# Double-buffered input staging for the bf16 three-way split, with the scratch stores moved to the scalar engine's queue and the sync engine's refill order rearranged

A Trainium2 kernel in raw Bass, reviewed for correctness before it was run.

## The reference

~~~python
import numpy as np
import jax
import jax.numpy as jnp
def _softmax(x, axis=-1):
    return jax.nn.softmax(x, axis=axis)
def _gelu(x):
    return jax.nn.gelu(x, approximate=True)
def _silu(x):
    return jax.nn.silu(x)
def _sigmoid(x):
    return jax.nn.sigmoid(x)
def _layernorm(x, axis=-1, eps=1e-05):
    m = jnp.mean(x, axis=axis, keepdims=True)
    v = jnp.var(x, axis=axis, keepdims=True)
    return (x - m) / jnp.sqrt(v + eps)
def _scatter_add(tgt, idx, src, axis=0):
    return tgt.at[idx].add(src)
def _segment_sum(src, seg, n):
    return jax.ops.segment_sum(src, seg, n)
kernel_name = 'mk_rec_standalone_d1_rec_r8_f6c60e'
def setup_inputs(seed: int=0):
    np.random.seed(seed)
    _w = jnp.asarray
    def _rec_inputs():
        import jax
        import jax.numpy as jnp
        _rk = jax.random.key(seed)
        r_x = -0.000520686 + 1.00062 * jax.random.normal(jax.random.fold_in(_rk, 1), (512, 32, 32), jnp.float32)
        return r_x
    r_x = _rec_inputs()
    def _L0_rec_setup():
        import jax, jax.numpy as jnp
        import numpy as np
        def _cin(x, Ws, bs):
            B, F, D = x.shape
            h = x
            directs = []
            n_layers = len(Ws)
            for i, (W, b) in enumerate(zip(Ws, bs)):
                O = W.shape[0]
                H = h.shape[1]
                z = jnp.einsum('bhd,bmd,ohm->bod', h, x, W.reshape(O, H, F))
                z = jax.nn.relu(z + b[None, :, None])
                if i < n_layers - 1:
                    half = O // 2
                    h, direct = (z[:, :half, :], z[:, half:, :])
                else:
                    direct = z
                directs.append(direct)
            out = jnp.concatenate(directs, axis=1)
            return jnp.sum(out, axis=-1)
        key = jax.random.key(seed)
        ks = jax.random.split(key, 4)
        B, F, D = (256, 32, 32)
        x = jax.random.normal(ks[0], (B, F, D), dtype=jnp.float32)
        W0 = jax.random.normal(ks[1], (128, 32 * F), dtype=jnp.float32) * 0.05
        W1 = jax.random.normal(ks[2], (128, 64 * F), dtype=jnp.float32) * 0.05
        W2 = jax.random.normal(ks[3], (1, 64 * F), dtype=jnp.float32) * 0.05
        return {'x': x, 'W0': W0, 'b0': jnp.zeros((128,), jnp.float32), 'W1': W1, 'b1': jnp.zeros((128,), jnp.float32), 'W2': W2, 'b2': jnp.zeros((1,), jnp.float32)}
    _L0_rec_all = _L0_rec_setup()
    _L0_rec_in = {k: v for k, v in _L0_rec_all.items() if k in ('W0', 'b0', 'W1', 'b1', 'W2', 'b2')}
    del _L0_rec_all
    return {'r_x': r_x, 'L0_rec_W0': _L0_rec_in['W0'], 'L0_rec_b0': _L0_rec_in['b0'], 'L0_rec_W1': _L0_rec_in['W1'], 'L0_rec_b1': _L0_rec_in['b1'], 'L0_rec_W2': _L0_rec_in['W2'], 'L0_rec_b2': _L0_rec_in['b2']}
def reference(r_x, L0_rec_W0, L0_rec_b0, L0_rec_W1, L0_rec_b1, L0_rec_W2, L0_rec_b2):
    import jax
    import jax.numpy as jnp
    def _L0_rec_ref(x, W0, b0, W1, b1, W2, b2):
        import jax, jax.numpy as jnp
        import numpy as np
        def _cin(x, Ws, bs):
            B, F, D = x.shape
            h = x
            directs = []
            n_layers = len(Ws)
            for i, (W, b) in enumerate(zip(Ws, bs)):
                O = W.shape[0]
                H = h.shape[1]
                z = jnp.einsum('bhd,bmd,ohm->bod', h, x, W.reshape(O, H, F))
                z = jax.nn.relu(z + b[None, :, None])
                if i < n_layers - 1:
                    half = O // 2
                    h, direct = (z[:, :half, :], z[:, half:, :])
                else:
                    direct = z
                directs.append(direct)
            out = jnp.concatenate(directs, axis=1)
            return jnp.sum(out, axis=-1)
        return _cin(x, (W0, W1, W2), (b0, b1, b2))
    y = _L0_rec_ref(r_x, L0_rec_W0, L0_rec_b0, L0_rec_W1, L0_rec_b1, L0_rec_W2, L0_rec_b2)
    return y
_drawn_inputs = setup_inputs
def setup_inputs(seed=0):
    import zlib
    import numpy as np
    out = dict(_drawn_inputs(seed))
    spreads = {'L0_rec_b0': (0.0, 0.1), 'L0_rec_b1': (0.0, 0.1)}
    factors = {}
    for name, (base, spread) in spreads.items():
        noise = np.random.default_rng([zlib.crc32(name.encode()), seed]).standard_normal(out[name].shape)
        drawn = base * np.exp(spread * noise) if base else spread * noise
        out[name] = jnp.asarray(drawn.astype(out[name].dtype))
    for name, factor in factors.items():
        out[name] = (out[name] * factor).astype(out[name].dtype)
    return out
~~~

## The kernel before

This version passed the check below.

~~~python
from contextlib import ExitStack
import concourse.bass as bass
from concourse import mybir
F32 = mybir.dt.float32
F32R = mybir.dt.float32r
BF16 = mybir.dt.bfloat16
ALU = mybir.AluOpType
ACT = mybir.ActivationFunctionType
AX_X = mybir.AxisListType.X
P = 128
FIELDS = 32
D = 32
CHUNK = 512
PAIR = 2 * CHUNK
HALF = 64
T0 = 5
T1 = 16
SLOTS = T0 + T1
SYM_ROWS = 16 * FIELDS + FIELDS // 2
PARTS = 3
RING = 7
AHEAD = 4
GROUP = 4
LO_ON_VECTOR = (4, 6, 8, 10, 12, 14, 16, 18)
LO_LAG = 2
B_PAIR = PAIR // D
LAYER2_TILE = 3
BLOCKS = PAIR // P
Q = PAIR // 4
STACKED = T0 - 1
PARTS_AT = {T0 + 5 * g + 2 * step: (step, g + 1) for g in range(3) for step in range(PARTS)}
CUTS = {T0 + 5 * g + 2 * step + 1: (step, g + 1) for g in range(3) for step in range(PARTS - 1)}
def count_lo(k, on_vector, first=0):
    return sum((s in LO_ON_VECTOR) == on_vector for s in range(first, k + 1))
class Slot:
    def __init__(self, i, k, last=False):
        first = T0 if last else 0
        self.k, self.i = k, i
        self.layer1 = k >= T0
        self.pair = i if self.layer1 else i + 1
        self.tile = k - T0 if self.layer1 else k
        self.before = T0 + SLOTS * i + (k - first)
        self.done = self.before + 1
        self.ring = (T0 + (SLOTS * i if last else 0) + k - first) % RING
        if self.layer1 and self.tile < 2:
            self.spread_free = None if isinstance(i, int) and i == 0 else self.before - 1 - (T0 - first)
        else:
            self.spread_free = self.before - 1
        self.on_vector = k in LO_ON_VECTOR
        self.stacked = k == STACKED
        self.lo = (count_lo(T0 - 1, self.on_vector) + count_lo(SLOTS - 1, self.on_vector) * i
                   + count_lo(k, self.on_vector, first))
class FirstSlot(Slot):
    def __init__(self, k):
        self.k, self.layer1, self.pair, self.tile = k, False, 0, k
        self.before, self.done = k, k + 1
        self.ring = k % RING
        self.on_vector = k in LO_ON_VECTOR
        self.stacked = k == STACKED
        self.lo = count_lo(k, self.on_vector)
def cin_kernel(nc, x, x_wrapped, x_cols, w0_straight, w0_mirrored, b0, w1, b1, w2, b2, sel, ident, pick_b, out):
    n_cols = x.shape[1]
    pairs = n_cols // PAIR
    last = pairs - 1
    q_cols = n_cols // 4
    group_cols = GROUP * Q
    samples = n_cols // D
    with ExitStack() as ctx:
        def sb(name, shape, dt=F32):
            return ctx.enter_context(nc.sbuf_tensor(name, shape, dt))
        def psum(name, shape):
            return ctx.enter_context(nc.psum_tensor(name, shape, F32))
        def sem(name):
            return ctx.enter_context(nc.semaphore(name))
        w0a = sb("w0a", [P, T0, P])
        w0b = sb("w0b", [P, T0, P])
        w1s = sb("w1s", [P, T1, P])
        w0_hi = sb("w0_hi", [P, T0, P], F32R)
        w0_lo = sb("w0_lo", [P, STACKED, P], F32R)
        w1_hi = sb("w1_hi", [P, T1, P], F32R)
        w1_lo = sb("w1_lo", [P, T1, P], F32R)
        w2s = sb("w2s", [HALF, FIELDS])
        b0s = sb("b0s", [P, 1])
        b1s = sb("b1s", [P, 1])
        b2s = sb("b2s", [P, 1])
        sels = sb("sels", [PARTS * FIELDS, T1, P], BF16)
        idents = sb("idents", [P, P])
        pick_bs = sb("pick_bs", [P, 4])
        xq = sb("xq", [P, group_cols])
        xq_parts = sb("xq_parts", [P, PARTS, group_cols], BF16)
        xp = sb("xp", [PARTS * FIELDS, PAIR], BF16)
        x4 = sb("x4", [P, PAIR])
        x_shifted = sb("x_shifted", [P, T0, PAIR])
        xt = sb("xt", [P, n_cols // P * FIELDS])
        prod = sb("prod", [P, RING, PAIR])
        hi = sb("hi", [P, RING, PAIR], F32R)
        lo = sb("lo", [P, RING, PAIR], F32R)
        h1 = sb("h1", [P, PAIR])
        h2 = sb("h2", [HALF, PAIR])
        direct = sb("direct", [P, PAIR])
        sums = sb("sums", [P, samples + B_PAIR])
        v = sb("v", [P, BLOCKS * FIELDS])
        z2_in = sb("z2_in", [P, BLOCKS * pairs])
        z2 = sb("z2", [P, BLOCKS * pairs])
        res = sb("res", [P, 4, P + 1])
        xe = psum("xe", [P, 2, 2, CHUNK])
        acc0 = psum("acc0", [P, 2, CHUNK])
        acc1 = psum("acc1", [P, 2, CHUNK])
        parts_dram = nc.dram_tensor("parts_scratch", (P, PARTS, q_cols), BF16, kind="Internal").ap()
        x_shifted_zeroed = sem("x_shifted_zeroed")
        w0_loaded = sem("w0_loaded")
        w1_loaded = sem("w1_loaded")
        small_loaded = sem("small_loaded")
        final_loaded = sem("final_loaded")
        w0_summed = sem("w0_summed")
        w_hi_ready = sem("w_hi_ready")
        w_lo_ready = sem("w_lo_ready")
        xq_loaded = sem("xq_loaded")
        part_ready = sem("part_ready")
        rest_ready = sem("rest_ready")
        parts_stored = sem("parts_stored")
        xp_loaded = sem("xp_loaded")
        layer0_loaded = sem("layer0_loaded")
        xt_loaded = sem("xt_loaded")
        xe_ready = sem("xe_ready")
        prod_ready = sem("prod_ready")
        hi_ready = sem("hi_ready")
        lo_vector_ready = sem("lo_vector_ready")
        lo_pool_ready = sem("lo_pool_ready")
        slot_done = sem("slot_done")
        h1_ready = sem("h1_ready")
        direct0_ready = sem("direct0_ready")
        direct1_ready = sem("direct1_ready")
        h2_ready = sem("h2_ready")
        direct_summed = sem("direct_summed")
        u_ready = sem("u_ready")
        v_ready = sem("v_ready")
        z2_summed = sem("z2_summed")
        z2_ready = sem("z2_ready")
        turned = sem("turned")
        z2_final = sem("z2_final")
        res_ready = sem("res_ready")
        stored = sem("stored")
        block = ctx.enter_context(nc.Block())
        x_q = x.rearrange("m (q j i) -> j m q i", j=4, i=Q)
        parts_q = parts_dram.rearrange("(j m) r n -> r m j n", j=4)
        n_groups = pairs // GROUP
        layer0_dmas = 4 + 4 + 3
        @block.sync
        def _(sp):
            def load_xq(g):
                if g:
                    sp.wait_ge(part_ready, PARTS * g)
                for j in range(4):
                    sp.dma_start(xq[j * FIELDS:(j + 1) * FIELDS, :].rearrange("p (q i) -> p q i", i=Q),
                                 x_q[j][:, g * GROUP:(g + 1) * GROUP, :]).then_inc(xq_loaded, 16)
            def store_parts(g):
                sp.wait_ge(part_ready, PARTS * (g + 1))
                sp.dma_start(parts_dram[:, :, g * group_cols:(g + 1) * group_cols], xq_parts[:, :, :]).then_inc(parts_stored, 16)
            def load_parts(q):
                for r in range(PARTS):
                    sp.dma_start(xp[r * FIELDS:(r + 1) * FIELDS, :].rearrange("p (j i) -> p j i", i=Q),
                                 parts_q[r][:, :, bass.ds(q * Q, Q)]).then_inc(xp_loaded, 16)
            def load_layer0(q):
                cols = bass.ds(q * PAIR, PAIR)
                for j in range(4):
                    rows = slice(j * FIELDS, (j + 1) * FIELDS)
                    sp.dma_start(x4[rows, :], x[:, cols]).then_inc(layer0_loaded, 16)
                    for_tiles = bass.AP(x_wrapped.tensor, j * n_cols, [[n_cols, FIELDS], [4 * n_cols, STACKED], [1, n_cols]])
                    sp.dma_start(x_shifted[rows, 0:STACKED, :], for_tiles[:, :, cols]).then_inc(layer0_loaded, 16)
                    if j < 3:
                        rest = slice(j * FIELDS, j * FIELDS + FIELDS // 2)
                        sp.dma_start(x_shifted[rest, STACKED, :], x[FIELDS // 2:, cols]).then_inc(layer0_loaded, 16)
            sp.wait_ge(x_shifted_zeroed, 1)
            load_layer0(0)
            sp.dma_start(w0a[:, :, :], w0_straight).then_inc(w0_loaded, 16)
            sp.dma_start(w0b[:, :, :], w0_mirrored).then_inc(w0_loaded, 16)
            load_xq(0)
            sp.dma_start(w1s[:, :, :], w1).then_inc(w1_loaded, 16)
            sp.dma_start(b0s[:, :], b0).then_inc(small_loaded, 16)
            sp.dma_start(b1s[:, :], b1).then_inc(small_loaded, 16)
            sp.dma_start(w2s[:, :], w2.rearrange("a (h m) -> (a h) m", m=FIELDS)).then_inc(small_loaded, 16)
            sp.dma_start(b2s[:, :], b2).then_inc(small_loaded, 16)
            sp.dma_start(sels[:, :, :], sel).then_inc(small_loaded, 16)
            store_parts(0)
            sp.wait_ge(parts_stored, 16)
            load_parts(0)
            sp.wait_ge(prod_ready, T0)
            load_layer0(1)
            for g in range(1, n_groups):
                load_xq(g)
                if g == 1:
                    sp.dma_start(xt[:, :], x_cols).then_inc(xt_loaded, 16)
                    sp.dma_start(idents[:, :], ident).then_inc(final_loaded, 16)
                    sp.dma_start(pick_bs[:, :], pick_b).then_inc(final_loaded, 16)
                store_parts(g)
            sp.wait_ge(parts_stored, 16 * n_groups)
            with sp.Fori(2, pairs) as q:
                sp.wait_ge(xe_ready, T1 * (q - 1))
                load_parts(q - 1)
                sp.wait_ge(prod_ready, T0 + SLOTS * (q - 2) + T0)
                load_layer0(q)
            sp.wait_ge(xe_ready, T1 * last)
            load_parts(last)
            sp.wait_ge(res_ready, 9)
            sp.dma_start(out.rearrange("(q r) c -> q r c", r=4), res[:, :, :]).then_inc(stored, 16)
            sp.wait_ge(stored, 16)
        @block.tensor
        def _(pe):
            def spread(slot):
                if slot.tile == 0:
                    pe.wait_ge(xp_loaded, 16 * PARTS * (slot.pair + 1))
                if slot.spread_free is not None:
                    pe.wait_ge(prod_ready, slot.spread_free)
                for c in range(2):
                    mm = pe.matmul(xe[:, slot.tile % 2, c, :], sels[:, slot.tile, :], xp[:, c * CHUNK:(c + 1) * CHUNK],
                                   start=True, stop=True)
                mm.then_inc(xe_ready, 1)
            def contract(slot, c):
                acc = acc1 if slot.layer1 else acc0
                w_hi, w_lo, tiles = (w1_hi, w1_lo, T1) if slot.layer1 else (w0_hi, w0_lo, T0)
                cols = slice(c * CHUNK, (c + 1) * CHUNK)
                if c == 0:
                    pe.wait_ge(hi_ready, slot.done)
                    if slot.stacked:
                        pe.wait_ge(lo_vector_ready if slot.on_vector else lo_pool_ready, slot.lo)
                first, final = slot.tile == 0, slot.tile == tiles - 1
                if slot.stacked:
                    mm = pe.matmul(acc[:, c, :], w_hi[:, slot.tile, :], hi[:, slot.ring, cols], start=False, stop=True)
                    if c == 1:
                        mm.then_inc(slot_done, 1)
                    return
                pe.matmul(acc[:, c, :], w_hi[:, slot.tile, :], hi[:, slot.ring, cols], start=first, stop=False)
                pe.matmul(acc[:, c, :], w_lo[:, slot.tile, :], hi[:, slot.ring, cols], start=False, stop=False)
                if c == 0:
                    pe.wait_ge(lo_vector_ready if slot.on_vector else lo_pool_ready, slot.lo)
                mm = pe.matmul(acc[:, c, :], w_hi[:, slot.tile, :], lo[:, slot.ring, cols], start=False, stop=final)
                if c == 1:
                    mm.then_inc(slot_done, 1)
            def layer2(i, place, free):
                pe.wait_ge(prod_ready, free)
                pe.wait_ge(h2_ready, i + 1)
                for a in range(BLOCKS):
                    mm = pe.matmul(xe[:, place, 0, a * FIELDS:(a + 1) * FIELDS], h2[:, a * P:(a + 1) * P], w2s[:, :],
                                   start=True, stop=True)
                mm.then_inc(u_ready, 1)
            def body(i, is_first=False, is_last=False, before_last=False):
                first_k = T0 if is_last else 0
                slots = [Slot(i, k, is_last) for k in range(first_k, SLOTS)]
                after = [] if is_last else [Slot(i + 1, k, before_last) for k in range(T0 if before_last else 0, SLOTS)]
                ahead = slots[AHEAD:] + after[:AHEAD]
                for n, slot in enumerate(slots):
                    if slot.k == 0:
                        pe.wait_ge(h1_ready, 2 * (i + 1))
                        pe.wait_ge(direct0_ready, i + 1)
                    if slot.k == T0 and not is_first:
                        pe.wait_ge(direct1_ready, i)
                        pe.wait_ge(h2_ready, i)
                    if n < len(ahead) and ahead[n].layer1:
                        if slot.layer1 and slot.tile == LAYER2_TILE + 1 and not is_first:
                            pe.wait_ge(v_ready, i)
                        spread(ahead[n])
                    for c in range(2):
                        contract(slot, c)
                    if slot.layer1 and slot.tile == LAYER2_TILE and not is_first:
                        layer2(i - 1, (slot.tile + 1 + AHEAD) % 2, slot.done + AHEAD - 1)
            pe.wait_ge(w_hi_ready, 1)
            pe.wait_ge(w_lo_ready, 2)
            opening = [FirstSlot(k) for k in range(T0)]
            for slot in opening:
                for c in range(2):
                    contract(slot, c)
            pe.wait_ge(w_hi_ready, 2)
            pe.wait_ge(w_lo_ready, 3)
            pe.wait_ge(small_loaded, 16 * 5)
            body(0, is_first=True)
            with pe.Fori(1, last - 1) as i:
                body(i)
            body(last - 1, before_last=True)
            body(last, is_last=True)
            layer2(last, 0, T0 + SLOTS * last + T1)
            pe.wait_ge(final_loaded, 32)
            pe.wait_ge(direct_summed, pairs + 1)
            for r in range(4):
                if r >= 2:
                    pe.wait_ge(res_ready, 2 * (r - 1))
                for half in range(2):
                    rows = slice(half * HALF, (half + 1) * HALF)
                    start = half * B_PAIR + r
                    mm = pe.transpose((acc0, acc1)[half][:, r % 2, 0:HALF],
                                      sums[rows, start:start + samples - 3:4], idents[rows, rows])
                mm.then_inc(turned, 1)
            pe.wait_ge(z2_ready, 1)
            pe.matmul(xe[:, 1, 0, 0:4], z2[:, :], pick_bs[:, :], start=True, stop=True).then_inc(z2_final, 1)
        @block.vector
        def _(dve):
            dve.memset(x_shifted[:, STACKED, :], 0.0).then_inc(x_shifted_zeroed, 1)
            def cut(step, g):
                dve.wait_ge(part_ready, PARTS * g + step + 1)
                dve.tensor_tensor(xq[:, :], xq[:, :], xq_parts[:, step, :], ALU.subtract).then_inc(rest_ready, 1)
            dve.wait_ge(w0_loaded, 32)
            dve.tensor_tensor(w0a[:, :, :], w0a[:, :, :], w0b[:, :, :], ALU.add).then_inc(w0_summed, 1)
            dve.wait_ge(w_hi_ready, 1)
            dve.tensor_tensor(w0_lo[:, :, :], w0a[:, 0:STACKED, :], w0_hi[:, 0:STACKED, :].bitcast(F32), ALU.subtract).then_inc(w_lo_ready, 1)
            mid = slice(FIELDS, 2 * FIELDS)
            dve.tensor_tensor(w0_hi[mid, STACKED, :], w0a[mid, STACKED, :], w0_hi[mid, STACKED, :].bitcast(F32),
                              ALU.subtract).then_inc(w_lo_ready, 1)
            def multiply(slot):
                if not isinstance(slot.done, int) or slot.done > RING:
                    dve.wait_ge(slot_done, slot.done - RING)
                if slot.layer1:
                    dve.wait_ge(xe_ready, T1 * slot.pair + slot.tile + 1)
                    spread = xe[:, slot.tile % 2, :, :].rearrange("p c n -> p (c n)")
                    dve.tensor_tensor(prod[:, slot.ring, :], spread, h1[:, :], ALU.mult).then_inc(prod_ready, 1)
                else:
                    dve.tensor_tensor(prod[:, slot.ring, :], x_shifted[:, slot.tile, :], x4[:, :],
                                      ALU.mult).then_inc(prod_ready, 1)
            def make_lo(slot):
                dve.wait_ge(hi_ready, slot.done)
                rows = slice(2 * FIELDS, 3 * FIELDS) if slot.stacked else slice(0, P)
                to = hi if slot.stacked else lo
                dve.tensor_tensor(to[rows, slot.ring, :], prod[rows, slot.ring, :], hi[rows, slot.ring, :].bitcast(F32),
                                  ALU.subtract).then_inc(lo_vector_ready, 1)
            def slots_of(slots, after):
                for n, slot in enumerate(slots):
                    multiply(slot)
                    if n >= LO_LAG and slots[n - LO_LAG].on_vector:
                        make_lo(slots[n - LO_LAG])
                    after(slot)
                for slot in slots[-LO_LAG:]:
                    if slot.on_vector:
                        make_lo(slot)
            def sum_direct(i, rows):
                dve.tensor_reduce(sums[rows, bass.ds(i * B_PAIR, B_PAIR)],
                                  direct[rows, :].rearrange("p (b d) -> p b d", d=D), AX_X, ALU.add).then_inc(direct_summed, 1)
            def layer2(i, place):
                dve.wait_ge(u_ready, i + 1)
                dve.tensor_tensor(v[:, :], xe[:, place, 0, 0:BLOCKS * FIELDS],
                                  xt[:, bass.ds(i * (BLOCKS * FIELDS), BLOCKS * FIELDS)], ALU.mult).then_inc(v_ready, 1)
                dve.wait_ge(v_ready, i + 1)
                dve.tensor_reduce(z2_in[:, bass.ds(i * BLOCKS, BLOCKS)], v[:, :].rearrange("p (a m) -> p a m", m=FIELDS),
                                  AX_X, ALU.add).then_inc(z2_summed, 1)
            def body(i, is_first=False, is_last=False):
                def after(slot):
                    if slot.k == T0 - 1:
                        dve.wait_ge(h1_ready, 2 * (i + 1))
                    if is_first and slot.k in CUTS:
                        cut(*CUTS[slot.k])
                    if slot.layer1 and slot.tile == LAYER2_TILE + AHEAD:
                        dve.wait_ge(direct0_ready, i + 1)
                        if not is_first:
                            dve.wait_ge(direct1_ready, i)
                        sum_direct(i, slice(0, HALF) if is_first else slice(0, P))
                        if not is_first:
                            layer2(i - 1, (slot.tile + 1) % 2)
                if is_last:
                    dve.wait_ge(h1_ready, 2 * (i + 1))
                else:
                    dve.wait_ge(layer0_loaded, 16 * layer0_dmas * (i + 2))
                slots_of([Slot(i, k, is_last) for k in range(T0 if is_last else 0, SLOTS)], after)
            dve.wait_ge(layer0_loaded, 16 * layer0_dmas)
            slots_of([FirstSlot(k) for k in range(T0)], lambda slot: None)
            cut(0, 0)
            dve.wait_ge(w_hi_ready, 2)
            dve.tensor_tensor(w1_lo[:, :, :], w1s[:, :, :], w1_hi[:, :, :].bitcast(F32), ALU.subtract).then_inc(w_lo_ready, 1)
            cut(1, 0)
            body(0, is_first=True)
            dve.wait_ge(xt_loaded, 16)
            with dve.Fori(1, last) as i:
                body(i)
            body(last, is_last=True)
            dve.wait_ge(direct1_ready, pairs)
            sum_direct(pairs, slice(HALF, P))
            layer2(last, 0)
            for r in range(4):
                dve.wait_ge(turned, r + 1)
                for half, acc in enumerate((acc0, acc1)):
                    dve.tensor_copy(res[:, r, half * HALF:(half + 1) * HALF], acc[:, r % 2, 0:HALF]).then_inc(res_ready, 1)
            dve.wait_ge(z2_final, 1)
            dve.tensor_copy(res[:, :, P:P + 1], xe[:, 1, 0, 0:4].rearrange("p (r a) -> p r a", a=1)).then_inc(res_ready, 1)
        @block.gpsimd
        def _(pool):
            def slots_of(slots):
                for slot in slots:
                    if not slot.on_vector:
                        pool.wait_ge(hi_ready, slot.done)
                        pool.tensor_tensor(lo[:, slot.ring, :], prod[:, slot.ring, :], hi[:, slot.ring, :].bitcast(F32),
                                           ALU.subtract).then_inc(lo_pool_ready, 1)
            slots_of([FirstSlot(k) for k in range(T0)])
            with pool.Fori(0, last) as i:
                slots_of([Slot(i, k) for k in range(SLOTS)])
            slots_of([Slot(last, k, True) for k in range(T0, SLOTS)])
        @block.scalar
        def _(act):
            def part(step, g):
                if step:
                    act.wait_ge(rest_ready, step + 2 * g)
                else:
                    act.wait_ge(xq_loaded, 64 * (g + 1))
                    if g:
                        act.wait_ge(parts_stored, 16 * g)
                act.activation(xq_parts[:, step, :], xq[:, :], ACT.Copy).then_inc(part_ready, 1)
            act.wait_ge(w0_summed, 1)
            act.activation(w0_hi[:, :, :], w0a[:, :, :], ACT.Copy).then_inc(w_hi_ready, 1)
            def make_hi(slot):
                act.wait_ge(prod_ready, slot.done)
                act.activation(hi[:, slot.ring, :], prod[:, slot.ring, :], ACT.Copy).then_inc(hi_ready, 1)
            def leave_layer0(i, done, is_first=False):
                act.wait_ge(slot_done, done)
                if not is_first:
                    act.wait_ge(prod_ready, T0 + SLOTS * i)
                for half in range(2):
                    act.activation(h1[half * HALF:(half + 1) * HALF, :],
                                   acc0[0:HALF, :, :].rearrange("p c n -> p (c n)"), ACT.Relu,
                                   bias=b0s[0:HALF, :]).then_inc(h1_ready, 1)
                if not is_first:
                    act.wait_ge(direct_summed, i)
                act.activation(direct[0:HALF, :], acc0[HALF:P, :, :].rearrange("p c n -> p (c n)"), ACT.Relu,
                               bias=b0s[HALF:P, :]).then_inc(direct0_ready, 1)
            def leave_layer1(i, done):
                act.wait_ge(slot_done, done)
                act.wait_ge(direct_summed, i + 1)
                act.activation(h2[:, :], acc1[0:HALF, :, :].rearrange("p c n -> p (c n)"), ACT.Relu,
                               bias=b1s[0:HALF, :]).then_inc(h2_ready, 1)
                act.activation(direct[HALF:P, :], acc1[HALF:P, :, :].rearrange("p c n -> p (c n)"), ACT.Relu,
                               bias=b1s[HALF:P, :]).then_inc(direct1_ready, 1)
            def body(i, is_first=False, is_last=False):
                leave_layer0(i, T0 if is_first else T0 + SLOTS * (i - 1) + T0, is_first)
                for slot in [Slot(i, k, is_last) for k in range(T0 if is_last else 0, SLOTS)]:
                    make_hi(slot)
                    if not is_first and slot.k == (T0 if is_last else T0 - 2):
                        leave_layer1(i - 1, T0 + SLOTS * i)
                    if is_first and slot.k in PARTS_AT:
                        part(*PARTS_AT[slot.k])
            for k in range(T0):
                make_hi(FirstSlot(k))
                if k == 1:
                    part(0, 0)
            act.wait_ge(w1_loaded, 16)
            act.activation(w1_hi[:, :, :], w1s[:, :, :], ACT.Copy).then_inc(w_hi_ready, 1)
            part(1, 0)
            part(2, 0)
            act.wait_ge(small_loaded, 16 * 5)
            body(0, is_first=True)
            with act.Fori(1, last) as i:
                body(i)
            body(last, is_last=True)
            leave_layer1(last, T0 + SLOTS * last + T1)
            act.wait_ge(z2_summed, pairs)
            act.activation(z2[:, :], z2_in[:, :], ACT.Relu, bias=b2s[:, :]).then_inc(z2_ready, 1)
def kernel(r_x, L0_rec_W0, L0_rec_b0, L0_rec_W1, L0_rec_b1, L0_rec_W2, L0_rec_b2):
    import numpy as np
    import ml_dtypes
    import concourse.bacc as bacc
    from concourse.bass_utils import run_bass_kernel_spmd
    samples, fields, d = r_x.shape
    x = np.ascontiguousarray(np.asarray(r_x).transpose(1, 0, 2)).reshape(fields, samples * d)
    x_cols = np.ascontiguousarray(x.reshape(fields, -1, P).transpose(2, 1, 0)).reshape(P, -1)
    w0 = np.asarray(L0_rec_W0).reshape(P, fields, fields)
    straight = np.zeros((P, T0, P), w0.dtype)
    mirrored = np.zeros((P, T0, P), w0.dtype)
    for s in range(17):
        m = np.arange(fields if s < 16 else fields // 2)
        for copy in range(3 if s == 16 else 1):
            rows = (s % 4 + copy) * fields + m
            straight[rows, s // 4] = w0[:, m, (m + s) % fields].T
            if s:
                mirrored[rows, s // 4] = w0[:, (m + s) % fields, m].T
    w1 = np.asarray(L0_rec_W1).reshape(P, HALF, T1, 2).transpose(3, 1, 2, 0)
    w1 = np.ascontiguousarray(w1).reshape(P, T1, P)
    sel = np.zeros((PARTS, fields, T1, P), np.float32)
    for t in range(T1):
        for half in range(2):
            sel[:, 2 * t + half, t, half * HALF:(half + 1) * HALF] = 1
    sel = sel.reshape(PARTS * fields, T1, P).astype(ml_dtypes.bfloat16)
    ident = np.eye(P, dtype=np.float32)
    pick_b = np.repeat(np.eye(4, dtype=np.float32), d, axis=0)
    arrays = {
        "x": x, "x_wrapped": np.concatenate([x, x[:fields // 2]]), "x_cols": x_cols, "w0_straight": straight, "w0_mirrored": mirrored,
        "b0": np.asarray(L0_rec_b0).reshape(P, 1), "w1": w1, "b1": np.asarray(L0_rec_b1).reshape(P, 1),
        "w2": np.asarray(L0_rec_W2), "b2": np.ascontiguousarray(np.broadcast_to(np.asarray(L0_rec_b2).reshape(1, 1), (P, 1))),
        "sel": sel, "ident": ident, "pick_b": pick_b,
    }
    nc = bacc.Bacc("TRN2", target_bir_lowering=False, num_devices=1)
    ins = {n: nc.dram_tensor(f"in_{n}", v.shape, mybir.dt.from_np(v.dtype), kind="ExternalInput").ap()
           for n, v in arrays.items()}
    out = nc.dram_tensor("out_0", (samples, P + 1), F32, kind="ExternalOutput").ap()
    cin_kernel(nc, *ins.values(), out)
    r = run_bass_kernel_spmd(nc, [{f"in_{n}": v for n, v in arrays.items()}], core_ids=[0])
    return r.results[0]["out_0"]
~~~

## The change

The change takes the splitting of x into three bf16 parts off the critical path of the sync queue. `xq` becomes a two-slot buffer, so the next column group can be fetched while the current one is being split. The scalar engine, which produces the parts, now also issues their stores to the DRAM scratch. The sync engine can therefore prefetch groups 1 and 2 back to back, and it refills layer 0 of pair 2 and the parts of pair 1 before all stores have finished.

~~~diff
--- before.py
+++ after.py
@@ -85,9 +85,9 @@
         b2s = sb("b2s", [P, 1])
         sels = sb("sels", [PARTS * FIELDS, T1, P], BF16)
         idents = sb("idents", [P, P])
         pick_bs = sb("pick_bs", [P, 4])
-        xq = sb("xq", [P, group_cols])
+        xq = sb("xq", [P, 2, group_cols])
         xq_parts = sb("xq_parts", [P, PARTS, group_cols], BF16)
         xp = sb("xp", [PARTS * FIELDS, PAIR], BF16)
         x4 = sb("x4", [P, PAIR])
         x_shifted = sb("x_shifted", [P, T0, PAIR])
@@ -148,16 +148,13 @@
         layer0_dmas = 4 + 4 + 3
         @block.sync
         def _(sp):
             def load_xq(g):
-                if g:
-                    sp.wait_ge(part_ready, PARTS * g)
+                if g >= 2:
+                    sp.wait_ge(part_ready, PARTS * (g - 1))
                 for j in range(4):
-                    sp.dma_start(xq[j * FIELDS:(j + 1) * FIELDS, :].rearrange("p (q i) -> p q i", i=Q),
+                    sp.dma_start(xq[j * FIELDS:(j + 1) * FIELDS, g % 2, :].rearrange("p (q i) -> p q i", i=Q),
                                  x_q[j][:, g * GROUP:(g + 1) * GROUP, :]).then_inc(xq_loaded, 16)
-            def store_parts(g):
-                sp.wait_ge(part_ready, PARTS * (g + 1))
-                sp.dma_start(parts_dram[:, :, g * group_cols:(g + 1) * group_cols], xq_parts[:, :, :]).then_inc(parts_stored, 16)
             def load_parts(q):
                 for r in range(PARTS):
                     sp.dma_start(xp[r * FIELDS:(r + 1) * FIELDS, :].rearrange("p (j i) -> p j i", i=Q),
                                  parts_q[r][:, :, bass.ds(q * Q, Q)]).then_inc(xp_loaded, 16)
@@ -181,26 +178,27 @@
             sp.dma_start(b1s[:, :], b1).then_inc(small_loaded, 16)
             sp.dma_start(w2s[:, :], w2.rearrange("a (h m) -> (a h) m", m=FIELDS)).then_inc(small_loaded, 16)
             sp.dma_start(b2s[:, :], b2).then_inc(small_loaded, 16)
             sp.dma_start(sels[:, :, :], sel).then_inc(small_loaded, 16)
-            store_parts(0)
             sp.wait_ge(parts_stored, 16)
             load_parts(0)
             sp.wait_ge(prod_ready, T0)
             load_layer0(1)
-            for g in range(1, n_groups):
-                load_xq(g)
-                if g == 1:
-                    sp.dma_start(xt[:, :], x_cols).then_inc(xt_loaded, 16)
-                    sp.dma_start(idents[:, :], ident).then_inc(final_loaded, 16)
-                    sp.dma_start(pick_bs[:, :], pick_b).then_inc(final_loaded, 16)
-                store_parts(g)
-            sp.wait_ge(parts_stored, 16 * n_groups)
-            with sp.Fori(2, pairs) as q:
+            load_xq(1)
+            load_xq(2)
+            sp.dma_start(xt[:, :], x_cols).then_inc(xt_loaded, 16)
+            sp.dma_start(idents[:, :], ident).then_inc(final_loaded, 16)
+            sp.dma_start(pick_bs[:, :], pick_b).then_inc(final_loaded, 16)
+            load_xq(3)
+            def refill(q):
+                sp.wait_ge(prod_ready, T0 + SLOTS * (q - 2) + T0)
+                load_layer0(q)
                 sp.wait_ge(xe_ready, T1 * (q - 1))
                 load_parts(q - 1)
-                sp.wait_ge(prod_ready, T0 + SLOTS * (q - 2) + T0)
-                load_layer0(q)
+            refill(2)
+            sp.wait_ge(parts_stored, 16 * n_groups)
+            with sp.Fori(3, pairs) as q:
+                refill(q)
             sp.wait_ge(xe_ready, T1 * last)
             load_parts(last)
             sp.wait_ge(res_ready, 9)
             sp.dma_start(out.rearrange("(q r) c -> q r c", r=4), res[:, :, :]).then_inc(stored, 16)
@@ -296,9 +294,9 @@
         def _(dve):
             dve.memset(x_shifted[:, STACKED, :], 0.0).then_inc(x_shifted_zeroed, 1)
             def cut(step, g):
                 dve.wait_ge(part_ready, PARTS * g + step + 1)
-                dve.tensor_tensor(xq[:, :], xq[:, :], xq_parts[:, step, :], ALU.subtract).then_inc(rest_ready, 1)
+                dve.tensor_tensor(xq[:, g % 2, :], xq[:, g % 2, :], xq_parts[:, step, :], ALU.subtract).then_inc(rest_ready, 1)
             dve.wait_ge(w0_loaded, 32)
             dve.tensor_tensor(w0a[:, :, :], w0a[:, :, :], w0b[:, :, :], ALU.add).then_inc(w0_summed, 1)
             dve.wait_ge(w_hi_ready, 1)
             dve.tensor_tensor(w0_lo[:, :, :], w0a[:, 0:STACKED, :], w0_hi[:, 0:STACKED, :].bitcast(F32), ALU.subtract).then_inc(w_lo_ready, 1)
@@ -398,9 +396,12 @@
                 else:
                     act.wait_ge(xq_loaded, 64 * (g + 1))
                     if g:
                         act.wait_ge(parts_stored, 16 * g)
-                act.activation(xq_parts[:, step, :], xq[:, :], ACT.Copy).then_inc(part_ready, 1)
+                act.activation(xq_parts[:, step, :], xq[:, g % 2, :], ACT.Copy).then_inc(part_ready, 1)
+            def store_parts(g):
+                act.wait_ge(part_ready, PARTS * (g + 1))
+                act.dma_start(parts_dram[:, :, g * group_cols:(g + 1) * group_cols], xq_parts[:, :, :]).then_inc(parts_stored, 16)
             act.wait_ge(w0_summed, 1)
             act.activation(w0_hi[:, :, :], w0a[:, :, :], ACT.Copy).then_inc(w_hi_ready, 1)
             def make_hi(slot):
                 act.wait_ge(prod_ready, slot.done)
@@ -429,8 +430,10 @@
                 for slot in [Slot(i, k, is_last) for k in range(T0 if is_last else 0, SLOTS)]:
                     make_hi(slot)
                     if not is_first and slot.k == (T0 if is_last else T0 - 2):
                         leave_layer1(i - 1, T0 + SLOTS * i)
+                    if is_first and slot.k - 1 in PARTS_AT and PARTS_AT[slot.k - 1][0] == PARTS - 1:
+                        store_parts(PARTS_AT[slot.k - 1][1])
                     if is_first and slot.k in PARTS_AT:
                         part(*PARTS_AT[slot.k])
             for k in range(T0):
                 make_hi(FirstSlot(k))
@@ -439,8 +442,9 @@
             act.wait_ge(w1_loaded, 16)
             act.activation(w1_hi[:, :, :], w1s[:, :, :], ACT.Copy).then_inc(w_hi_ready, 1)
             part(1, 0)
             part(2, 0)
+            store_parts(0)
             act.wait_ge(small_loaded, 16 * 5)
             body(0, is_first=True)
             with act.Fori(1, last) as i:
                 body(i)
~~~

## The check

The check is the build for the chip, then a run in the instruction-level simulator with its race detector on. The run must end, and the outputs must be finite and agree with the reference within bounds. The ways it can end:

A. it passes
B. a data race: two accesses to the same memory (SBUF, PSUM or DRAM) that nothing orders, a PSUM bank conflict among them
C. a semaphore race: a wait that different increments can meet, or an increment or clear that is not ordered with a wait and can change what the wait sees
D. deadlock or hang: instructions wait on each other for ever, whether the build finds the cycle, the simulator stops, or the run times out
E. NaN or inf turns up in an output or on the way
F. wrong values: finite, but they differ from the reference by more than the check allows
G. a read of memory that was never written or still holds another tile's data, or an access out of bounds
H. the build refuses the kernel: no space, an operand or instruction that the hardware rules do not allow, or a check of the builder such as low-precision accumulation
I. the chip stops the program with an error

## The review, before the run

**Sizes.** The input has 16384 columns, so `pairs` = 16, `n_groups` = 4, `group_cols` = 1024 and `q_cols` = 4096. `xq` grows from 4 KiB to 8 KiB per partition. The SBUF tensors sum to about 201,000 bytes per partition, against about 208 KiB (212,992) usable. PSUM is untouched.

**`xq` slots, reuse.** Group g uses slot `g % 2` in the load, in `cut` and in `part`.
- `load_xq(2)` overwrites slot 0 after `part_ready` >= 3, so after `part(2, 0)`, which itself follows `cut(1, 0)` through `rest_ready`. Safe.
- `load_xq(3)` overwrites slot 1 after `part_ready` >= 6. Safe.
- `load_xq(1)` writes a fresh slot. Safe.

**`xq_loaded`, the least trusted place.** Each group adds 4 × 16 = 64, all on one semaphore. The reader is `act.wait_ge(xq_loaded, 64 * (g + 1))`.

Before the change, `load_xq(g)` waited for `PARTS * g` parts. ACT had therefore already seen 64·g before the next group's loads were issued, and only one group was ever in flight.

Now SP runs `load_xq(1)` and `load_xq(2)` in succession. The second one's only guard is `part_ready` >= 3. That value was already implied by the earlier `sp.wait_ge(parts_stored, 16)`, because store 0 waits for three parts. Nothing makes SP wait for group 1 to land.

From a value of 64, eight DMAs worth 128 increments are therefore outstanding together. ACT's group 1 wait needs 128, which is any 64 of those. Group 2 completions can fill the count while part of `xq[:, 1, :]` is still in flight.

The same happens one step later. `load_xq(3)` needs only `part_ready` >= 6, which proves 128 and not 192. Group 3 increments can help meet the group 2 wait for 192.

Sharing the SP queue does not repair this. The Trainium skill's page "DMA: Bandwidth & Descriptors" says completion is not FIFO per issuing engine. It names two in-flight DMAs counted on one semaphore as a hazard and asks for one semaphore per in-flight slot. The second buffer slot came without a second semaphore.

**Other DMA counts.**
- `layer0_loaded`: 11 DMAs per pair. `load_layer0(q)` follows a `prod_ready` value that implies the previous 176·q was waited for. Safe.
- `xp_loaded`: `load_parts(q-1)` follows `xe_ready` 16(q-1), so the previous load was consumed. Safe.
- `small_loaded`, `w0_loaded` and `final_loaded` are waited for at their totals. Safe.

**`parts_stored` and `xq_parts`.** ACT now issues the store after `part_ready` >= 3(g+1). `part(0, g)` waits for `parts_stored` >= 16·g, so only one store is in flight and the overwrite is ordered. `PARTS_AT` puts step 2 at slots 9, 14 and 19, so the stores come at slots 10, 15 and 20, each before the next `part`. Safe.

**DRAM scratch.** `load_parts(1)` in `refill(2)` may overlap store 3. It reads columns 256..511, while that store writes columns 3072..4095. Group 0 was already waited for at 16. Pairs 4 and later are loaded only after `parts_stored` reaches 64. Safe unless strided ranges are compared by their bounding box.

**Progress.** `load_xq(3)` needs group 1 split at ACT slot 9 of body 0. That needs layer 0 of pair 1 and the parts of pair 0, both issued earlier. Layer 0 of pair 2 is issued before SP waits for `parts_stored` >= 64, and store 3 depends on body 0 and on loads issued earlier. In the loop, each refill waits on body q-2, whose inputs came from earlier refills. No cycle found.

**Numerics and shapes.** The arithmetic is unchanged. `xq[rows, g % 2, :]` is still a [32, 1024] view before `rearrange`. No new uninitialised read appears if loads finish in order.

The remaining doubt is whether the detector treats loads on one queue as completing in order. No earlier line of this kernel relies on that.

Chances: A 0.14, B 0.08, C 0.71, D 0.02, E 0.01, F 0.01, G 0.01, H 0.02, I 0.00.
Forecast: C

## The result

The version failed with a semaphore race.

~~~text
SemaphoreRace: Activation (I-1763) waits for semaphore $108 xq_loaded >= 128, which can be met by SP (I-92) (incremented it to 80), SP (I-93) (incremented it to 96), SP (I-94) (incremented it to 112), SP (I-95) (incremented it to 128) and also by SP (I-97) (incremented it to 144), SP (I-98) (incremented it to 160), SP (I-99) (incremented it to 176), SP (I-100) (incremented it to 192): on hardware the wait may pass after either.
~~~

## The repair

A later version passed the same check. Against the failing version:

~~~diff
--- before.py
+++ after.py
@@ -21,10 +21,10 @@
 RING = 7
 AHEAD = 4
 GROUP = 4
-LO_ON_VECTOR = (4, 6, 8, 10, 12, 14, 16, 18)
+LO_ON_VECTOR = (1, 4, 7, 9, 14, 16, 19)
 LO_LAG = 2
 B_PAIR = PAIR // D
-LAYER2_TILE = 3
+LAYER2_TILE = 5
 BLOCKS = PAIR // P
 Q = PAIR // 4
 STACKED = T0 - 1
@@ -115,7 +115,7 @@
         w0_summed = sem("w0_summed")
         w_hi_ready = sem("w_hi_ready")
         w_lo_ready = sem("w_lo_ready")
-        xq_loaded = sem("xq_loaded")
+        xq_loaded = [sem(f"xq_loaded{place}") for place in range(2)]
         part_ready = sem("part_ready")
         rest_ready = sem("rest_ready")
         parts_stored = sem("parts_stored")
@@ -153,7 +153,7 @@
                     sp.wait_ge(part_ready, PARTS * (g - 1))
                 for j in range(4):
                     sp.dma_start(xq[j * FIELDS:(j + 1) * FIELDS, g % 2, :].rearrange("p (q i) -> p q i", i=Q),
-                                 x_q[j][:, g * GROUP:(g + 1) * GROUP, :]).then_inc(xq_loaded, 16)
+                                 x_q[j][:, g * GROUP:(g + 1) * GROUP, :]).then_inc(xq_loaded[g % 2], 16)
             def load_parts(q):
                 for r in range(PARTS):
                     sp.dma_start(xp[r * FIELDS:(r + 1) * FIELDS, :].rearrange("p (j i) -> p j i", i=Q),
@@ -394,7 +394,7 @@
                 if step:
                     act.wait_ge(rest_ready, step + 2 * g)
                 else:
-                    act.wait_ge(xq_loaded, 64 * (g + 1))
+                    act.wait_ge(xq_loaded[g % 2], 64 * (g // 2 + 1))
                     if g:
                         act.wait_ge(parts_stored, 16 * g)
                 act.activation(xq_parts[:, step, :], xq[:, g % 2, :], ACT.Copy).then_inc(part_ready, 1)
~~~

## Which parts matter

Each of these was run through the same check:

- only the part of the repair at lines 24 to 27 (from `LO_ON_VECTOR = (4, 6, 8, 10, 12, 14, 16, 18)`) of the failing version: failed with a semaphore race, as before
- the repair without its part at lines 24 to 27 (from `LO_ON_VECTOR = (4, 6, 8, 10, 12, 14, 16, 18)`) of the failing version: passed the check

## Why

**The fault.** One semaphore counts the loads of both slots of the new two-slot buffer. Every load of every group ends in `.then_inc(xq_loaded, 16)`, and the scalar engine waits with `act.wait_ge(xq_loaded, 64 * (g + 1))`.

**Before the change.** `load_xq(g)` waited for `part_ready` to reach `PARTS * g`. That value implies that ACT had passed its wait for 64·g. Only one group of four DMAs was in flight at a time, so each count had one meaning.

**After the change.** The guard became `if g >= 2:` with `PARTS * (g - 1)`, and SP issues `load_xq(1)` and `load_xq(2)` one after the other. Group 1 has no wait of its own. Group 2 waits for `part_ready` >= 3, which shows that group 0 has been split. SP's earlier `sp.wait_ge(parts_stored, 16)` already implied that value, because ACT issues store 0 only after three parts. Nothing makes group 2 wait for group 1 to land.

**The arithmetic of the message.** Group 0 leaves the semaphore at 64. The four loads of group 1 bring it to 80, 96, 112 and 128; these are I-92 to I-95 in the message. The four loads of group 2 bring it to 144, 160, 176 and 192; these are I-97 to I-100.

The wait for 128 is `part(0, 1)`, the first copy of group 1 out of `xq[:, 1, :]`. It needs 64 more increments, and 128 are outstanding. Increments from group 2, which fill slot 0, can complete the count while some of slot 1 is still on its way. The wait therefore does not identify the data that it guards.

**What the repair does.** `xq_loaded` becomes a list of two semaphores. The load increments `xq_loaded[g % 2]`, and ACT waits for `64 * (g // 2 + 1)` on the same one. Groups 0 and 2 count 64 and 128 on the first, groups 1 and 3 on the second.

Within one semaphore the loads are now ordered. `load_xq(2)` follows `part_ready` >= 3, so ACT has already passed 64 on the first semaphore. `load_xq(3)` follows `part_ready` >= 6, so ACT has passed 64 on the second. Groups 1 and 2 can still be in flight together, but they count apart.

This is a cure. Each wait can now be met only by the loads of its own slot and trip, and the prefetch is kept.

**What has nothing to do with it.** The new `LO_ON_VECTOR` tuple and `LAYER2_TILE = 5` change which slots make their low part on the vector engine and where layer 2 is placed. With those lines alone the kernel failed with a semaphore race as before. With the repair minus those lines it passed. The three hunks on `xq_loaded` are therefore sufficient.

**What is not settled.** The message names only the wait for 128. By the same reading, group 3 increments could help meet the wait for 192, since `load_xq(3)` proves only that 128 was passed. No run shows that wait reported. Restoring the old one-group-at-a-time guard should also remove the race, at the cost of the overlap (not run).

## On a chip

Yes, it could do harm: `part(0, 1)` could copy rows of `xq[:, 1, :]` that have not landed, which would put wrong parts into the scratch without any error. This rests on the Trainium skill's page "DMA: Bandwidth & Descriptors", which reports stale partitions observed on trn2 when two in-flight DMAs shared a semaphore; this kernel itself was not shown running on a chip.

## The review in hindsight

The review forecast C and named the wait that the tool reported. The deciding step was to ask what the guard of the second load proves: "That value was already implied by the earlier `sp.wait_ge(parts_stored, 16)`". From there it counted "eight DMAs worth 128 increments are therefore outstanding together" against a wait that needs 64 of them, which is the message's list of 80 to 128 and 144 to 192.

Comparing with the old guard also helped, because it showed what the earlier version had relied on without saying so. The remark that "The second buffer slot came without a second semaphore" is the repair in one sentence.

It kept a doubt about whether the detector takes loads on one queue as finishing in order. The result closes that doubt: it does not for these loads.

Its further claim about the wait for 192 follows from the code, but the message does not show it. No step in the review is contradicted by the runs.

## What to carry to other kernels

When a buffer goes from one slot to two, look at the semaphore that counts its loads: a shared count no longer tells one group's loads from the next group's once two groups may be in flight. For each wait on a DMA semaphore, list every increment that may be outstanding at that point, and require that the value can be reached only by the loads being waited for. Issue order on one queue does not supply that; the skill page on DMA says completion is not FIFO per issuing engine and asks for one semaphore per in-flight slot. Check also that reloading a slot is ordered after the earlier wait on that same slot's semaphore and after the last read of the slot, as it is in the version that passed, there through `part_ready`.
